# A change to a kernel

A Trainium2 kernel in raw Bass. Each change is traced through the code before it is run; then its result is given, and at the end why.

## The inputs

From the reference program:

~~~python
kernel_name = 'mk_seq_postln_d1_jaxref_r4_cb6094'
_drawn_inputs = setup_inputs
def setup_inputs(seed: int=0):
    np.random.seed(seed)
    _w = jnp.asarray
    def _L0_attn_setup():
        import jax, jax.numpy as jnp
        import numpy as np
        B, T, D = (4, 1024, 256)
        def _rmsnorm(y, w):
            return y * jax.lax.rsqrt(jnp.mean(y * y, axis=-1, keepdims=True) + 1e-06) * w
        key = jax.random.key(seed)
        ks = jax.random.split(key, 6)
        std = np.sqrt(2.0 / D).astype(np.float32)
        return {'x': jax.random.normal(ks[0], (B, T, D), dtype=jnp.float32), 'Wr': jax.random.normal(ks[1], (D, D), dtype=jnp.float32) * std, 'Wk': jax.random.normal(ks[2], (D, D), dtype=jnp.float32) * std, 'Wv': jax.random.normal(ks[3], (D, D), dtype=jnp.float32) * std, 'Wo': jax.random.normal(ks[4], (D, D), dtype=jnp.float32) * std, 'decay': jnp.ones((D,), dtype=jnp.float32) * 0.99, 'ln_w': jnp.ones((D,), dtype=jnp.float32)}
    _L0_attn_in = _L0_attn_setup()
    def _L0_ffn_setup():
        import jax, jax.numpy as jnp
        import numpy as np
        def _binarize(w):
            alpha = jax.lax.stop_gradient(jnp.mean(jnp.abs(w), axis=1, keepdims=True))
            bw = alpha * jnp.sign(w)
            return w + jax.lax.stop_gradient(bw - w)
        key = jax.random.key(seed)
        k1, k2, k3, k4, k5 = jax.random.split(key, 5)
        D, H = (256, 1024)
        x = jax.random.normal(k1, (64, 196, D), dtype=jnp.float32)
        w1 = jax.random.normal(k2, (H, D), dtype=jnp.float32) * 0.02
        b1 = jax.random.normal(k3, (H,), dtype=jnp.float32) * 0.02
        w2 = jax.random.normal(k4, (D, H), dtype=jnp.float32) * 0.02
        b2 = jax.random.normal(k5, (D,), dtype=jnp.float32) * 0.02
        return {'x': x, 'w1': w1, 'b1': b1, 'w2': w2, 'b2': b2}
    _L0_ffn_in = _L0_ffn_setup()
    _d = {'L0_attn_x': _L0_attn_in['x'], 'L0_attn_Wr': _L0_attn_in['Wr'], 'L0_attn_Wk': _L0_attn_in['Wk'], 'L0_attn_Wv': _L0_attn_in['Wv'], 'L0_attn_Wo': _L0_attn_in['Wo'], 'L0_attn_decay': _L0_attn_in['decay'], 'L0_attn_ln_w': _L0_attn_in['ln_w'], 'L0_ffn_w1': _L0_ffn_in['w1'], 'L0_ffn_b1': _L0_ffn_in['b1'], 'L0_ffn_w2': _L0_ffn_in['w2'], 'L0_ffn_b2': _L0_ffn_in['b2']}
    _x0 = _d['L0_attn_x']
    _d['L0_attn_x'] = jax.random.normal(jax.random.fold_in(jax.random.key(seed), 1), (8, 2048, 256), dtype=_x0.dtype)
    del _x0
    return _d
def setup_inputs(seed=0):
    import zlib
    import numpy as np
    out = dict(_drawn_inputs(seed))
    spreads = {'L0_attn_decay': (0.9900000095367432, 0.2), 'L0_attn_ln_w': (1.0, 0.2)}
    factors = {'L0_ffn_b1': 8.0, 'L0_ffn_b2': 2.923}
    for name, (base, spread) in spreads.items():
        noise = np.random.default_rng([zlib.crc32(name.encode()), seed]).standard_normal(out[name].shape)
        drawn = base * np.exp(spread * noise) if base else spread * noise
        out[name] = jnp.asarray(drawn.astype(out[name].dtype))
    for name, factor in factors.items():
        out[name] = (out[name] * factor).astype(out[name].dtype)
    return out
~~~

## The kernel

This version passes the check below. Parts that the changes do not touch are left out, as marked.

~~~python
import concourse.bass as bass
from concourse import mybir
from contextlib import ExitStack
P = 128
def postln_layer_kernel(nc, x, Wr, Wk, Wv, Wo, decay, ln_w, w1, b1, w2, b2, out):
    fp32, fp16, i32 = mybir.dt.float32, mybir.dt.float16, mybir.dt.int32
    ALU, ACT, AX = mybir.AluOpType, mybir.ActivationFunctionType, mybir.AxisListType
    RMAX = bass.bass_isa.ReduceOp.max
    B, T, D = x.shape
    H = w1.shape[0]
    CH = 512
    CPB = T // CH
    NCH = B * CPB
    TT = CH // P
    DC = D // P
# ... lines 16 to 22 stand in the diff
    CLIP_DEC = 1e-7
    x_v = x.rearrange("b (c tt p) d -> (b c) p tt d", c=CPB, p=P)
    out_v = out.rearrange("b (c tt p) d -> (b c) p tt d", c=CPB, p=P)
    ctx = ExitStack()
    with ctx:
        def sb(name, shape, dt=fp32):
            return ctx.enter_context(nc.sbuf_tensor(name, shape, dt))
        def sem(name):
            return ctx.enter_context(nc.semaphore(name))
        ident = sb("ident", [P, P])
        ident16 = sb("ident16", [P, P], fp16)
        ones_col = sb("ones_col", [P, 1])
# ... lines 35 to 41 stand in the diff
        b1c = sb("b1c", [P, HC])
        b2r = sb("b2r", [P, D])
        alpha2r = sb("alpha2r", [P, D])
        hid_scale = sb("hid_scale", [P, 1])
        decay_f = sb("decay_f", [P, DC, CH])
# ... lines 47 to 49 left out
        wo_in = sb("wo_in", [P, DC, D])
        w1_in = sb("w1_in", [P, HC, D])
        w2_in = sb("w2_in", [P, DC, H])
        w1_sgn = sb("w1_sgn", [P, HC, D], fp16)
        w2_sgn = sb("w2_sgn", [P, DC, H], fp16)
        steps = sb("steps", [P, T])
# ... lines 56 to 64 stand in the diff
        alpha2_sq = sb("alpha2_sq", [P, DC, P])
        x_in = [sb(f"x_in{n}", [P, TT, D]) for n in range(CPB)]
        x_max = sb("x_max", [P, CPB, 2])
        x_scl = sb("x_scl", [P, CPB, 5])
        x_hi = sb("x_hi", [P, DC, CH], fp16)
        x_lo = sb("x_lo", [P, DC, CH], fp16)
        r_tanh = sb("r_tanh", [P, DC, CH])
        k_sb = sb("k_sb", [P, DC, CH])
        kv = sb("kv", [P, DC, CH])
# ... lines 74 to 82 stand in the diff
        u_mv = sb("u_mv", [P, TT, 2])
        u_ve = sb("u_ve", [P, TT])
        u_rstd = sb("u_rstd", [P, TT])
        x1 = sb("x1", [P, TT, D])
        x1b = [sb(f"x1b{n}", [P, TT, D]) for n in range(2)]
        x1_hi = sb("x1_hi", [P, DC, CH], fp16)
        x1_lo = sb("x1_lo", [P, DC, CH], fp16)
        hid = sb("hid", [P, HC, CH])
        hid_hi = sb("hid_hi", [P, HC, CH], fp16)
        hid_lo = sb("hid_lo", [P, HC, CH], fp16)
        z = [sb(f"z{n}", [P, TT, D]) for n in range(2)]
        z_st = sb("z_st", [P, TT, 6])
        z_mv = sb("z_mv", [P, TT, 2])
        z_ve = sb("z_ve", [P, TT])
        z_rstd = sb("z_rstd", [P, TT])
# ... lines 98 to 103 stand in the diff
        ps_f = ctx.enter_context(nc.psum_tensor("ps_f", [P, 2, CH], fp32))
        ps_r = ctx.enter_context(nc.psum_tensor("ps_r", [P, 3, CH], fp32))
        ps_s = ctx.enter_context(nc.psum_tensor("ps_s", [P, CH], fp32))
        f1_bank = [ps_f[:, 0, :], ps_f[:, 1, :], ps_r[:, 2, :]]
        NF = len(f1_bank)
        proj_bank = [ps_o[:, 0, :], ps_o[:, 1, :], ps_f[:, 0, :]]
        o_tok = ps_o[:, :, :].rearrange("p a (b d) -> p (a b) d", d=D)
        s_proj_in, s_wo_in, s_w1_in, s_w2_in = (sem(n) for n in ("proj_in_s", "wo_in_s", "w1_in_s", "w2_in_s"))
        s_small_in = sem("small_in_s")
        s_zeroed, s_ident, s_const = sem("zeroed_s"), sem("ident_s"), sem("const_s")
        s_wmax, s_wamax = sem("wmax_s"), sem("wamax_s")
# ... lines 115 to 120 stand in the diff
        s_xamax = sem("xamax_s")
        s_xtmp = sem("xtmp_s")
# ... lines 123 to 131 stand in the diff
        s_stored = [sem(f"stored_s{n}") for n in range(2)]
        def stand_alone(eng):
            eng.sem_inc(s_passed[eng is nc.vector], 1)
        def steps_of(eng, prologue, step):
            prologue()
            with eng.Fori(0, B - 1) as b:
                for j in range(CPB):
                    step(b * CPB + j, b, j, NCH)
# ... lines 140 to 146 stand in the diff
        def _(sp):
            def load(c, b, j):
# ... lines 149 to 170 left out
        def _(pe):
# ... lines 172 to 182 left out
            def R(c, first, looped=True):
                pe.wait_ge(s_xh, c + 1)
                pe.wait_ge(s_xl, c + 1)
                for ec in range(DC):
                    for m in range(3):
# ... lines 188 to 196 left out
                        for w, xx in ((proj_hi, x_hi), (proj_hi, x_lo), (proj_lo, x_hi)):
                            for dc in range(DC):
                                last = nc.tensor.matmul(ps_r[:, m, :], w[:, m, dc, ec * P:(ec + 1) * P],
                                                        xx[:, dc, :], start=(n == 0), stop=(n == 3 * DC - 1))
# ... lines 201 to 221 stand in the diff
                if not first:
                    pe.wait_ge(s_gelu, HC * c)
                transposes(ps_f, x1, c).then_inc(s_t1, 1)
            def F1(c, left, first=False):
                pe.wait_ge(s_x1h, c + 1)
                pe.wait_ge(s_x1l, c + 1)
                for hc in range(HC):
# ... lines 229 to 234 left out
                    for dc in range(DC):
                        for n, xx in enumerate((x1_hi, x1_lo)):
                            last = nc.tensor.matmul(f1_bank[hc % NF], w1T[:, dc, hc * P:(hc + 1) * P],
                                                    xx[:, dc, :], start=(dc == 0 and n == 0),
                                                    stop=(dc == DC - 1 and n == 1))
                    last.then_inc(s_f1, 1)
            def F2(c, left):
# ... lines 242 to 247 stand in the diff
                        for n, hh in enumerate((hid_hi, hid_lo)):
                            last = nc.tensor.matmul(o_tok[:, tt, :], hh[:, hc, tt * P:(tt + 1) * P],
                                                    w2T[:, hc, :], start=(hc == 0 and n == 0),
                                                    stop=(hc == HC - 1 and n == 1))
                    if tt % 2:
                        last.then_inc(s_f2, 1)
# ... lines 254 to 294 left out
            def prologue():
# ... lines 296 to 299 left out
                O(0, 0)
                w2_transposes()
                R(1, False, looped=False)
# ... lines 303 to 323 stand in the diff
            def xh(c, j):
                act.wait_ge(s_tx, c + 1)
                act.wait_ge(s_xscl, c + 1)
                nc.scalar.activation(x_hi[:, :, :], ps_r[:, 0:DC, :], ACT.Copy,
                                     scale=x_scl[:, j, 0:1]).then_inc(s_xh, 1)
            def rk(c, j, ecs=range(DC)):
                for ec in ecs:
                    act.wait_ge(s_proj, 6 * c + 3 * ec + 1)
                    nc.scalar.activation(r_tanh[:, ec, :], ps_r[:, 0, :], ACT.Tanh,
                                         scale=x_scl[:, j, 2:3]).then_inc(s_rk, 1)
                    act.wait_ge(s_proj, 6 * c + 3 * ec + 2)
                    nc.scalar.activation(k_sb[:, ec, :], ps_r[:, 1, :], ACT.Copy,
                                         scale=x_scl[:, j, 3:4]).then_inc(s_rk, 1)
# ... lines 337 to 348 stand in the diff
                                         scale=f1_scale[:, hc:hc + 1]).then_inc(s_gelu, 1)
            def hh(c, part):
                act.wait_ge(s_gelu, HC * c + part.stop)
                nc.scalar.activation(hid_hi[:, part, :], hid[:, part, :], ACT.Copy,
                                     scale=hid_scale[:, :]).then_inc(s_hh, part.stop - part.start)
            act.dma_start(lnw_c[:, :], ln_w.rearrange("(c p) -> p c", p=P),
# ... lines 355 to 364 left out
            for n in range(3):
                act.wait_ge(s_setup_pe, n + 1)
                act.wait_ge(s_wscl, 1)
                nc.scalar.activation(proj_hi[:, n].rearrange("p c e -> p (c e)"), proj_bank[n], ACT.Copy,
                                     scale=w_scl[:, n:n + 1]).then_inc(s_proj_hi, 1)
            def clip_table():
                act.wait_ge(s_setup_a, 2)
                act.wait_ge(s_const, 1)
# ... lines 373 to 378 stand in the diff
                    nc.scalar.activation(abs_w1[:, hc, :], w1_in[:, hc, :], ACT.Abs,
                                         accum_out=alpha1[:, hc:hc + 1]).then_inc(s_alpha, 1)
            def alphas2():
                act.wait_ge(s_w2_in, 16)
                for dc in range(DC):
                    nc.scalar.activation(abs_w2[:, dc, :], w2_in[:, dc, :], ACT.Abs,
                                         accum_out=alpha2[:, dc:dc + 1]).then_inc(s_alpha, 1)
# ... lines 386 to 389 left out
            def w2_copies():
                act.wait_ge(s_setup_pe, 6)
                for half in range(2):
                    dst = w2T[:, half * 4:half * 4 + 4, :].rearrange("p a d -> p (a d)")
                    nc.scalar.activation(dst, ps_f[:, half, :].bitcast(fp16), ACT.Copy).then_inc(s_wcopy, 1)
            def prologue():
                xh(0, 0)
                clip_table()
# ... lines 398 to 405 stand in the diff
                xh(2, 2)
# ... lines 407 to 430 stand in the diff
            def xmax(c, b, j):
                dve.wait_ge(s_x_in[j], 16 * b + 16)
                nc.vector.tensor_reduce(x_max[:, j, 0:1], x_in[j][:, :, :], AX.XY, ALU.max,
                                        apply_absolute_value=True).then_inc(s_xmax, 1)
            def xl(c, j):
                dve.wait_ge(s_xh, c + 1)
                nc.vector.scalar_tensor_tensor(out=x_lo[:, :, :], in0=ps_r[:, 0:DC, :], scalar=x_scl[:, j, 0:1],
                                               in1=x_hi[:, :, :], op0=ALU.mult,
                                               op1=ALU.subtract).then_inc(s_xl, 1)
            def kvs(c, j, ec):
                dve.wait_ge(s_proj, 6 * c + 3 * ec + 3)
                dve.wait_ge(s_rk, 4 * c + 2 * ec + 2)
                nc.vector.scalar_tensor_tensor(out=kv[:, ec, :], in0=ps_r[:, 2, :], scalar=x_scl[:, j, 4:5],
                                               in1=k_sb[:, ec, :], op0=ALU.mult,
                                               op1=ALU.mult).then_inc(s_kv, 1)
            def scans(c, j, ec):
                dve.wait_ge(s_kvg, 2 * c + ec + 1)
                first = state[(j + 1) % 2][:, ec, CH - 1:CH] if j % CPB else 0.0
                nc.vector.tensor_tensor_scan(state[j % 2][:, ec, :], decay_f[:, ec, :], kvg[:, ec, :], first,
                                             ALU.mult, ALU.add).then_inc(s_scan, 1)
                dve.wait_ge(s_scan, 2 * c + ec + 1)
# ... lines 452 to 463 stand in the diff
                                                   op1=ALU.add).then_inc(s_u, 1)
                for tt in range(TT):
                    dve.wait_ge(s_u, TT * c + tt + 1)
                    nc.vector.bn_stats(u_st[:, tt, :], u[:, tt, :]).then_inc(s_ust, 1)
                dve.wait_ge(s_ust, TT * c + TT)
                stand_alone(dve)
                for tt in range(TT):
                    nc.vector.bn_aggr(u_mv[:, tt, :], u_st[:, tt, :]).then_inc(s_umv, 1)
            def norm1(c):
                dve.wait_ge(s_urstd, c + 1)
                for tt in range(TT):
                    nc.vector.tensor_scalar(x1[:, tt, :], u[:, tt, :], u_mv[:, tt, 0:1], u_rstd[:, tt:tt + 1],
                                            ALU.subtract, ALU.mult).then_inc(s_x1, 1)
            def x1l(c):
                dve.wait_ge(s_x1h, c + 1)
# ... lines 479 to 491 stand in the diff
                                            ALU.mult).then_inc(s_zmul, 1)
            def zstats(c, j):
                for tt in range(TT):
                    dve.wait_ge(s_zadd, 2 * c + tt // 2 + 1)
                    nc.vector.bn_stats(z_st[:, tt, :], z[j % 2][:, tt, :]).then_inc(s_zst, 1)
                dve.wait_ge(s_zst, TT * c + TT)
                stand_alone(dve)
                for tt in range(TT):
                    nc.vector.bn_aggr(z_mv[:, tt, :], z_st[:, tt, :]).then_inc(s_zmv, 1)
            def norm2(c, b, j):
                dve.wait_ge(s_zrstd, c + 1)
                dve.wait_ge(s_stored[j % 2], 16 * (2 * b + j // 2) + 16)
                for tt in range(TT):
                    nc.vector.tensor_scalar(z_out[j % 2][:, tt, :], z[j % 2][:, tt, :], z_mv[:, tt, 0:1],
                                            z_rstd[:, tt:tt + 1], ALU.subtract, ALU.mult).then_inc(s_zout, 1)
            chain = sem("dve_setup_chain")
            done = [0]
            def link(ins):
                done[0] += 1
                ins.then_inc(chain, 1)
                dve.wait_ge(chain, done[0])
# ... lines 513 to 526 left out
            for n in range(3):
                dve.wait_ge(s_proj_hi, n + 1)
                nc.vector.scalar_tensor_tensor(out=proj_lo[:, n].rearrange("p c e -> p (c e)"), in0=proj_bank[n],
                                               scalar=w_scl[:, n:n + 1],
                                               in1=proj_hi[:, n].rearrange("p c e -> p (c e)"), op0=ALU.mult,
                                               op1=ALU.subtract).then_inc(s_setup_ev, 1)
                if n == 0:
                    xl(0, 0)
            def decay_rows():
                dve.wait_ge(s_const, 1)
# ... lines 537 to 547 stand in the diff
                link(nc.vector.tensor_scalar(dst[:, :, :], src[:, :, :], 0.0, None, ALU.is_lt))
                nc.vector.scalar_tensor_tensor(out=dst[:, :, :], in0=src[:, :, :], scalar=0.0, in1=dst[:, :, :],
                                               op0=ALU.is_gt, op1=ALU.subtract).then_inc(s_sgn, 1)
            def hidden_bound():
                dve.wait_ge(s_alpha, HC + DC)
# ... lines 553 to 566 stand in the diff
                                                   ALU.mult)
                last.then_inc(s_setup_v, 1)
            def alpha_rows():
                dve.wait_ge(s_setup_pe, 7)
                nc.vector.tensor_copy(alpha2r[:, :], ps_r[:, 2, 0:D]).then_inc(s_alpha, 1)
                dve.wait_ge(s_alpha, HC + DC + 1)
# ... lines 573 to 630 stand in the diff
            def scales(c, j):
                pool.wait_ge(s_xmax, c + 1)
                stand_alone(pool)
                nc.gpsimd.partition_all_reduce(x_max[:, j, 1:2], x_max[:, j, 0:1], P, RMAX).then_inc(s_xamax, 1)
                pool.wait_ge(s_xamax, c + 1)
                stand_alone(pool)
                nc.gpsimd.tensor_scalar(x_scl[:, j, 1:2], x_max[:, j, 1:2], TINY, 1.0 / TOP, ALU.max,
                                        ALU.mult).then_inc(s_xtmp, 1)
                pool.wait_ge(s_xtmp, c + 1)
                nc.gpsimd.tensor_tensor(x_scl[:, j, 0:1], x_scl[:, j, 1:2], neg_one[:, :], ALU.pow)
                nc.gpsimd.tensor_tensor(x_scl[:, j, 2:5], w_inv[:, :],
                                        x_scl[:, j, 1:2].to_broadcast([P, 3]), ALU.mult).then_inc(s_xscl, 1)
            def gate(c, j, ecs=range(DC)):
                for ec in ecs:
# ... lines 645 to 656 stand in the diff
                nc.gpsimd.tensor_scalar(u_ve[:, :], u_mv[:, :, 1], EPS_LN, 1.0, ALU.add, ALU.mult).then_inc(s_uve, 1)
                pool.wait_ge(s_uve, c + 1)
                nc.gpsimd.tensor_tensor(u_rstd[:, :], u_ve[:, :], neg_half[:, :], ALU.pow).then_inc(s_urstd, 1)
            def add_b2(c, j):
                pool.wait_ge(s_x1, TT * c + TT)
# ... lines 662 to 667 stand in the diff
                    pool.wait_ge(s_zmul, 2 * c + half + 1)
                    part = z[j % 2][:, 2 * half:2 * half + 2, :]
                    nc.gpsimd.tensor_tensor(part, part, x1b[j % 2][:, 2 * half:2 * half + 2, :],
                                            ALU.add).then_inc(s_zadd, 1)
            def root_z(c):
                pool.wait_ge(s_zmv, TT * c + TT)
                stand_alone(pool)
                nc.gpsimd.tensor_scalar(z_ve[:, :], z_mv[:, :, 1], EPS_LN, 1.0, ALU.add, ALU.mult).then_inc(s_zve, 1)
                pool.wait_ge(s_zve, c + 1)
                nc.gpsimd.tensor_tensor(z_rstd[:, :], z_ve[:, :], neg_half[:, :], ALU.pow).then_inc(s_zrstd, 1)
            nc.gpsimd.memset(ident[:, :], 0.0).then_inc(s_zeroed, 1)
            nc.gpsimd.memset(ident16[:, :], 0.0).then_inc(s_zeroed, 1)
            nc.gpsimd.memset(ones_col[:, :], 1.0)
# ... lines 681 to 686 stand in the diff
                                        pattern=[[-1, P]], channel_multiplier=1).then_inc(s_ident, 1)
            nc.gpsimd.memset(log_clip[:, :], LOG_CLIP)
            nc.gpsimd.iota(steps[:, :], [[1, T]], base=0, channel_multiplier=0,
                           allow_small_or_imprecise_dtypes=True).then_inc(s_const, 1)
            pool.wait_ge(s_wmax, 3)
            nc.gpsimd.partition_all_reduce(w_amax[:, 0:3], w_max[:, 0:3], P, RMAX).then_inc(s_wamax, 1)
            def prologue():
# ... lines 694 to 727 stand in the diff
_INS = ['L0_attn_x', 'L0_attn_Wr', 'L0_attn_Wk', 'L0_attn_Wv', 'L0_attn_Wo', 'L0_attn_decay', 'L0_attn_ln_w',
        'L0_ffn_w1', 'L0_ffn_b1', 'L0_ffn_w2', 'L0_ffn_b2']
# ... lines 730 to 748 left out
~~~

## The check

Each version is built for the chip and then run in the instruction-level simulator with its race detector on. The run must end, and the outputs must be finite and agree with the reference within bounds. A version can fail by a data race, a semaphore race, a deadlock, NaN or inf, wrong values, a read of memory that it has not written, or a refusal by the build. The simulator fills memory that was never written with NaN and refuses most reads of bytes that still belong to an earlier tile.

## Change 1, to the kernel above

~~~diff
--- before.py
+++ after.py
@@ -16,7 +16,9 @@
     HC = H // P
     TOP = 16384.0
     X1S = 2048.0
+    YTOP = 32768.0
     HTOP = 32768.0
+    TINY_ROOT = 1e-15
     TINY = 1e-30
     EPS_RMS, EPS_LN = 1e-6, 1e-5
     CLIP_SCALE, LOG_CLIP = 1e-10, 23.025850929940457
@@ -35,7 +37,9 @@
         ones_sq = sb("ones_sq", [P, P])
         proj_hi = sb("proj_hi", [P, 3, DC, D], fp16)
         proj_lo = sb("proj_lo", [P, 3, DC, D], fp16)
-        woT = sb("woT", [P, DC, D])
+        wo_hi = sb("wo_hi", [P, DC, D], fp16)
+        wo_lo = sb("wo_lo", [P, DC, D], fp16)
+        wo_inv = sb("wo_inv", [P, 1])
         w1T = sb("w1T", [P, DC, H], fp16)
         w2T = sb("w2T", [P, HC, D], fp16)
         f1_scale = sb("f1_scale", [P, HC])
@@ -56,9 +60,10 @@
         lnw_c = sb("lnw_c", [P, DC])
         dec_c = sb("dec_c", [P, 3, DC])
         log_clip = sb("log_clip", [P, 1])
-        w_max = sb("w_max", [P, 4])
-        w_amax = sb("w_amax", [P, 4])
-        w_scl = sb("w_scl", [P, 4])
+        w_max = sb("w_max", [P, 6])
+        w_amax = sb("w_amax", [P, 6])
+        w_scl = sb("w_scl", [P, 6])
+        lnw_scl = sb("lnw_scl", [P, DC])
         alpha1 = sb("alpha1", [P, HC])
         alpha2 = sb("alpha2", [P, DC])
         hid_bound = sb("hid_bound", [P, 2, HC])
@@ -74,9 +79,16 @@
         kvg = sb("kvg", [P, DC, CH])
         state = [sb(f"state{n}", [P, DC, CH]) for n in range(2)]
         y = sb("y", [P, DC, CH])
+        y_hi = sb("y_hi", [P, DC, CH], fp16)
+        y_lo = sb("y_lo", [P, DC, CH], fp16)
+        y_norm = sb("y_norm", [P, 2, DC])
+        y_q = sb("y_q", [P, 2])
+        y_scl = sb("y_scl", [P, 1])
+        y_inv = sb("y_inv", [P, 2])
         y_sq = sb("y_sq", [P, DC, CH])
         y_sqs = sb("y_sqs", [P, CH])
         ms = sb("ms", [P, TT])
+        root = sb("root", [P, TT])
         rms = sb("rms", [P, TT])
         u = sb("u", [P, TT, D])
         u_st = sb("u_st", [P, TT, 6])
@@ -98,6 +110,7 @@
         z_out = [sb(f"z_out{n}", [P, TT, D]) for n in range(2)]
         neg_one = sb("neg_one", [P, 1])
         neg_half = sb("neg_half", [P, TT])
+        half_one = sb("half_one", [P, 1])
         abs_w1 = hid[:, 0:HC // 2, :].rearrange("p a (b d) -> p (a b) d", d=D)
         abs_w2 = hid[:, HC // 2:HC, :].rearrange("p (c a) t -> p c (a t)", c=DC)
         ps_o = ctx.enter_context(nc.psum_tensor("ps_o", [P, 2, CH], fp32))
@@ -115,6 +128,7 @@
         s_setup_pe, s_setup_ev, s_setup_v, s_setup_a = (sem(n) for n in ("setup_pe", "setup_ev", "setup_v", "setup_a"))
         s_sgn, s_wcopy, s_ready = sem("sgn_s"), sem("wcopy_s"), sem("weights_ready_s")
         s_winv, s_wscl, s_proj_hi, s_alpha, s_clip = sem("winv_s"), sem("wscl_s"), sem("proj_hi_s"), sem("alpha_s"), sem("clip_s")
+        s_lnw, s_wo_hi = sem("lnw_s"), sem("wo_hi_s")
         s_passed = [sem("passed_pool_s"), sem("passed_dve_s")]
         s_x_in = [sem(f"x_in_s{n}") for n in range(CPB)]
         s_xmax, s_xscl = sem("xmax_s"), sem("xscl_s")
@@ -123,9 +137,13 @@
         s_tx, s_xh, s_xl = sem("tx_s"), sem("xh_s"), sem("xl_s")
         s_proj, s_rk, s_kv, s_kvg = sem("proj_s"), sem("rk_s"), sem("kv_s"), sem("kvg_s")
         s_scan, s_y, s_ysq, s_ysqs = sem("scan_s"), sem("y_s"), sem("ysq_s"), sem("ysqs_s")
+        s_ynorm, s_yq, s_yq2, s_yscl, s_yinv, s_yinv2, s_yh, s_yl = (sem(n) for n in (
+            "ynorm_s", "yq_s", "yq2_s", "yscl_s", "yinv_s", "yinv2_s", "yh_s", "yl_s"))
+        s_sums, s_root = sem("sums_s"), sem("root_s")
         s_o, s_ms, s_rms, s_u = sem("o_s"), sem("ms_s"), sem("rms_s"), sem("u_s")
         s_ust, s_umv, s_uve, s_urstd = sem("ust_s"), sem("umv_s"), sem("uve_s"), sem("urstd_s")
         s_x1, s_x1b, s_t1, s_x1h, s_x1l = sem("x1_s"), sem("x1b_s"), sem("t1_s"), sem("x1h_s"), sem("x1l_s")
+        s_hh_odd = sem("hh_odd_s")
         s_f1, s_gelu, s_hh, s_hl = sem("f1_s"), sem("gelu_s"), sem("hh_s"), sem("hl_s")
         s_f2, s_zmul, s_zadd = sem("f2_s"), sem("zmul_s"), sem("zadd_s")
         s_zst, s_zmv, s_zve, s_zrstd, s_zout = sem("zst_s"), sem("zmv_s"), sem("zve_s"), sem("zrstd_s"), sem("zout_s")
@@ -140,7 +158,7 @@
             for j in range(CPB):
                 step((B - 1) * CPB + j, B - 1, j, CPB - j)
         def tile_groups(left):
-            n = HC // 2 if left > 2 else 2
+            n = HC // 2 if left > 2 else 1
             return [slice(h, h + n) for h in range(0, HC, n)]
         block = ctx.enter_context(nc.Block())
         @block.sync
@@ -201,21 +219,26 @@
                                 n += 1
                         last.then_inc(s_proj, 1)
             def O(c, k):
-                pe.wait_ge(s_y, 2 * c + 2)
+                pe.wait_ge(s_ysqs, c + 1)
+                if k:
+                    pe.wait_ge(s_ms, c)
+                for tt in range(TT):
+                    last = nc.tensor.matmul(ps_s[:, tt:tt + 1], y_sqs[:, tt * P:(tt + 1) * P], ones_col[:, :],
+                                            start=True, stop=True)
+                last.then_inc(s_sums, 1)
+                pe.wait_ge(s_yh, c + 1)
+                pe.wait_ge(s_yl, c + 1)
                 if k >= 2:
                     pe.wait_ge(s_zmul, 2 * c - 2)
                 elif k == 1:
                     pe.wait_ge(s_u, TT)
                 for tt in range(TT):
+                    n = 0
                     for dc in range(DC):
-                        nc.tensor.matmul(o_tok[:, tt, :], y[:, dc, tt * P:(tt + 1) * P], woT[:, dc, :],
-                                         start=(dc == 0), stop=(dc == DC - 1))
-                pe.wait_ge(s_ysqs, c + 1)
-                if k:
-                    pe.wait_ge(s_ms, c)
-                for tt in range(TT):
-                    last = nc.tensor.matmul(ps_s[:, tt:tt + 1], y_sqs[:, tt * P:(tt + 1) * P], ones_col[:, :],
-                                            start=True, stop=True)
+                        for yy, w in ((y_hi, wo_hi), (y_hi, wo_lo), (y_lo, wo_hi)):
+                            last = nc.tensor.matmul(o_tok[:, tt, :], yy[:, dc, tt * P:(tt + 1) * P], w[:, dc, :],
+                                                    start=(n == 0), stop=(n == 3 * DC - 1))
+                            n += 1
                 last.then_inc(s_o, 1)
             def T1(c, first):
                 pe.wait_ge(s_x1, TT * c + TT)
@@ -242,6 +265,8 @@
                 if left > 1:
                     pe.wait_ge(s_u, TT * c + 2 * TT)
                 for tt in range(TT):
+                    if tt == TT - 1 and left > 1:
+                        T1(c + 1, False)
                     for hc in range(HC):
                         if tt == 0:
                             pe.wait_ge(s_hl, HC * c + hc + 1)
@@ -303,21 +328,19 @@
                 TX(2, 0, 2)
                 pe.wait_ge(s_wcopy, 4)
                 T1(0, True)
-                O(1, 1)
                 alpha_row()
                 F1(0, NCH, first=True)
+                O(1, 1)
             def step(i, b, j, left):
                 if left > 2:
                     R(i + 2, False)
                 F2(i, left)
-                if left > 1:
-                    T1(i + 1, False)
                 if left > 3:
                     TX(i + 3, b + (j + 3) // CPB, (j + 3) % CPB)
-                if left > 2:
-                    O(i + 2, 2)
                 if left > 1:
                     F1(i + 1, left - 1)
+                if left > 2:
+                    O(i + 2, 2)
             steps_of(pe, prologue, step)
         @block.scalar
         def _(act):
@@ -337,12 +360,16 @@
             def ysq(c):
                 for ec in range(DC):
                     act.wait_ge(s_y, 2 * c + ec + 1)
-                    nc.scalar.activation(y_sq[:, ec, :], y[:, ec, :], ACT.Square).then_inc(s_ysq, 1)
+                    nc.scalar.activation(y_sq[:, ec, :], y[:, ec, :], ACT.Square,
+                                         accum_out=y_norm[:, 0, ec:ec + 1]).then_inc(s_ysq, 1)
+            def yh(c):
+                act.wait_ge(s_yscl, c + 1)
+                nc.scalar.activation(y_hi[:, :, :], y[:, :, :], ACT.Copy, scale=y_scl[:, :]).then_inc(s_yh, 1)
             def x1h(c):
                 act.wait_ge(s_t1, c + 1)
                 nc.scalar.activation(x1_hi[:, :, :], ps_f[:, :, :], ACT.Copy, scale=X1S).then_inc(s_x1h, 1)
-            def gelu(c):
-                for hc in range(HC):
+            def gelu(c, tiles=range(HC)):
+                for hc in tiles:
                     act.wait_ge(s_f1, HC * c + hc + 1)
                     nc.scalar.activation(hid[:, hc, :], f1_bank[hc % NF], ACT.Gelu,
                                          bias=b1c[:, hc:hc + 1],
@@ -373,6 +400,12 @@
                 for dc in range(DC):
                     nc.scalar.activation(clip_g[:, dc, :], steps[:, :], ACT.Exp, bias=log_clip[:, :],
                                          scale=dec_c[:, 2, dc:dc + 1]).then_inc(s_setup_a, 1)
+            def wo_split_hi():
+                act.wait_ge(s_setup_pe, 4)
+                act.wait_ge(s_lnw, 1)
+                for dc in range(DC):
+                    nc.scalar.activation(wo_hi[:, dc, :], ps_s[:, dc * D:(dc + 1) * D], ACT.Copy,
+                                         scale=lnw_scl[:, dc:dc + 1]).then_inc(s_wo_hi, 1)
             def alphas1():
                 act.wait_ge(s_w1_in, 16)
                 for hc in range(HC):
@@ -398,8 +431,10 @@
                 rk(0, 0)
                 xh(1, 1)
                 alphas1()
+                wo_split_hi()
                 w1_copies()
                 ysq(0)
+                yh(0)
                 alphas2()
                 w2_copies()
                 rk(1, 1)
@@ -407,24 +442,31 @@
                 x1h(0)
                 act.wait_ge(s_ready, 1)
                 ysq(1)
-                gelu(0)
+                gelu(0, range(2))
+                yh(1)
+                gelu(0, range(2, HC))
                 act.wait_ge(s_ready, 2)
+                for part in tile_groups(NCH):
+                    hh(0, part)
             def step(i, b, j, left):
-                parts = tile_groups(left)
-                for part in parts[:-1]:
-                    hh(i, part)
-                if left > 2:
-                    rk(i + 2, (j + 2) % CPB, (0,))
-                hh(i, parts[-1])
-                if left > 2:
-                    rk(i + 2, (j + 2) % CPB, (1,))
+                if left > 2:
+                    rk(i + 2, (j + 2) % CPB)
                     ysq(i + 2)
                 if left > 1:
                     x1h(i + 1)
+                if left > 2:
+                    yh(i + 2)
                 if left > 3:
                     xh(i + 3, (j + 3) % CPB)
-                if left > 1:
+                if left > 3:
                     gelu(i + 1)
+                    for part in tile_groups(left - 1):
+                        hh(i + 1, part)
+                elif left > 1:
+                    for part in tile_groups(left - 1):
+                        gelu(i + 1, range(part.start, part.stop))
+                        if left > 2 or part.start % 2 == 0:
+                            hh(i + 1, part)
             steps_of(act, prologue, step)
         @block.vector
         def _(dve):
@@ -452,12 +494,18 @@
                 nc.vector.scalar_tensor_tensor(out=y[:, ec, :], in0=r_tanh[:, ec, :], scalar=1.0,
                                                in1=state[j % 2][:, ec, :], op0=ALU.add,
                                                op1=ALU.mult).then_inc(s_y, 1)
+            def yl(c):
+                dve.wait_ge(s_yh, c + 1)
+                nc.vector.scalar_tensor_tensor(out=y_lo[:, :, :], in0=y[:, :, :], scalar=y_scl[:, :],
+                                               in1=y_hi[:, :, :], op0=ALU.mult,
+                                               op1=ALU.subtract).then_inc(s_yl, 1)
             def mean_sq(c):
-                dve.wait_ge(s_o, c + 1)
+                dve.wait_ge(s_sums, c + 1)
                 nc.vector.tensor_scalar(ms[:, :], ps_s[:, 0:TT], 1.0 / D, 4.0 * EPS_RMS, ALU.mult,
                                         ALU.add).then_inc(s_ms, 1)
             def residual1(c, j):
                 dve.wait_ge(s_rms, c + 1)
+                dve.wait_ge(s_o, c + 1)
                 for tt in range(TT):
                     nc.vector.scalar_tensor_tensor(out=u[:, tt, :], in0=o_tok[:, tt, :], scalar=rms[:, tt:tt + 1],
                                                    in1=x_in[j][:, tt, :], op0=ALU.mult,
@@ -479,13 +527,18 @@
                 nc.vector.scalar_tensor_tensor(out=x1_lo[:, :, :], in0=ps_f[:, :, :], scalar=X1S,
                                                in1=x1_hi[:, :, :], op0=ALU.mult,
                                                op1=ALU.subtract).then_inc(s_x1l, 1)
-            def hl(c, part):
-                dve.wait_ge(s_hh, HC * c + part.stop)
+            def hl(c, part, n=None):
+                if n is None:
+                    dve.wait_ge(s_hh, HC * c + part.stop)
+                elif n % 2 == 0:
+                    dve.wait_ge(s_hh, HC * c + n // 2 + 1)
+                else:
+                    dve.wait_ge(s_hh_odd, n // 2 + 1)
                 nc.vector.scalar_tensor_tensor(out=hid_lo[:, part, :], in0=hid[:, part, :], scalar=hid_scale[:, :],
                                                in1=hid_hi[:, part, :], op0=ALU.mult,
                                                op1=ALU.subtract).then_inc(s_hl, part.stop - part.start)
-            def zmul(c, j):
-                for half in range(2):
+            def zmul(c, j, halves=range(2)):
+                for half in halves:
                     dve.wait_ge(s_f2, 2 * c + half + 1)
                     nc.vector.tensor_tensor(z[j % 2][:, 2 * half:2 * half + 2, :], o_tok[:, 2 * half:2 * half + 2, :],
                                             alpha2r[:, :].unsqueeze(1).to_broadcast([P, 2, D]),
@@ -537,11 +590,26 @@
                 for dc in range(DC):
                     nc.vector.tensor_scalar(decay_f[:, dc, :], steps[:, 0:CH], 0.0, dec_c[:, 1, dc:dc + 1],
                                             ALU.mult, ALU.add)
-            def wo():
-                dve.wait_ge(s_setup_pe, 4)
-                for dc in range(DC):
-                    last = nc.vector.tensor_scalar(woT[:, dc, :], ps_s[:, dc * D:(dc + 1) * D], lnw_c[:, dc:dc + 1],
-                                                   None, ALU.mult)
+            def wo_maxima():
+                dve.wait_ge(s_wo_in, 16)
+                nc.vector.tensor_reduce(w_max[:, 3:4], wo_in[:, :, :], AX.XY, ALU.max,
+                                        apply_absolute_value=True).then_inc(s_wmax, 1)
+                nc.vector.tensor_reduce(w_max[:, 4:5], lnw_c[:, :], AX.X, ALU.max,
+                                        apply_absolute_value=True).then_inc(s_wmax, 1)
+            def wo_scale():
+                dve.wait_ge(s_wamax, 2)
+                link(nc.vector.tensor_scalar_max(w_max[:, 3:5], w_amax[:, 3:5], TINY_ROOT))
+                link(nc.vector.tensor_scalar(w_max[:, 3:4], w_max[:, 3:4], w_max[:, 4:5], 1.0 / TOP, ALU.mult,
+                                             ALU.mult))
+                nc.vector.tensor_copy(wo_inv[:, :], w_max[:, 3:4])
+                link(nc.vector.reciprocal(w_scl[:, 3:4], w_max[:, 3:4]))
+                nc.vector.tensor_scalar(lnw_scl[:, :], lnw_c[:, :], w_scl[:, 3:4], None, ALU.mult).then_inc(s_lnw, 1)
+            def wo_split_lo():
+                for dc in range(DC):
+                    dve.wait_ge(s_wo_hi, dc + 1)
+                    last = nc.vector.scalar_tensor_tensor(out=wo_lo[:, dc, :], in0=ps_s[:, dc * D:(dc + 1) * D],
+                                                          scalar=lnw_scl[:, dc:dc + 1], in1=wo_hi[:, dc, :],
+                                                          op0=ALU.mult, op1=ALU.subtract)
                 last.then_inc(s_setup_v, 1)
             def sign(src, dst, landed):
                 dve.wait_ge(landed, 16)
@@ -553,14 +621,14 @@
                 link(nc.vector.scalar_tensor_tensor(out=hid_bound[:, 0, :], in0=b1c[:, :], scalar=-1.0,
                                                     in1=b1c[:, :], op0=ALU.mult, op1=ALU.max))
                 link(nc.vector.tensor_tensor(hid_bound[:, 1, :], hid_bound[:, 0, :], alpha1[:, :], ALU.add))
-                nc.vector.tensor_reduce(w_max[:, 3:4], hid_bound[:, 1, :], AX.X, ALU.max).then_inc(s_wmax, 1)
+                nc.vector.tensor_reduce(w_max[:, 5:6], hid_bound[:, 1, :], AX.X, ALU.max).then_inc(s_wmax, 1)
                 nc.vector.tensor_scalar_mul(f1_scale[:, :], alpha1[:, :], 1.0 / (D * X1S)).then_inc(s_ready, 1)
             def hidden_scale():
-                dve.wait_ge(s_wamax, 2)
-                link(nc.vector.tensor_scalar_max(w_max[:, 3:4], w_amax[:, 3:4], TINY))
-                link(nc.vector.reciprocal(w_scl[:, 3:4], w_max[:, 3:4]))
-                nc.vector.tensor_scalar_mul(hid_scale[:, :], w_scl[:, 3:4], HTOP).then_inc(s_ready, 1)
-                link(nc.vector.tensor_scalar(alpha2[:, :], alpha2[:, :], w_max[:, 3:4], 1.0 / (H * HTOP), ALU.mult,
+                dve.wait_ge(s_wamax, 3)
+                link(nc.vector.tensor_scalar_max(w_max[:, 5:6], w_amax[:, 5:6], TINY))
+                link(nc.vector.reciprocal(w_scl[:, 5:6], w_max[:, 5:6]))
+                nc.vector.tensor_scalar_mul(hid_scale[:, :], w_scl[:, 5:6], HTOP).then_inc(s_ready, 1)
+                link(nc.vector.tensor_scalar(alpha2[:, :], alpha2[:, :], w_max[:, 5:6], 1.0 / (H * HTOP), ALU.mult,
                                              ALU.mult))
                 for dc in range(DC):
                     last = nc.vector.tensor_scalar(alpha2_sq[:, dc, :], ones_sq[:, :], alpha2[:, dc:dc + 1], None,
@@ -573,58 +641,75 @@
             def prologue():
                 decay_rows()
                 xmax(1, 0, 1)
+                wo_maxima()
                 for dc in range(DC):
                     dve.wait_ge(s_setup_a, 3 + dc)
                     nc.vector.tensor_scalar_min(clip_g[:, dc, :], clip_g[:, dc, :], 1.0).then_inc(s_clip, 1)
                 kvs(0, 0, 0)
-                sign(w1_in, w1_sgn, s_w1_in)
                 kvs(0, 0, 1)
-                wo()
+                wo_scale()
                 scans(0, 0, 0)
                 scans(0, 0, 1)
+                sign(w1_in, w1_sgn, s_w1_in)
                 xl(1, 1)
+                wo_split_lo()
+                yl(0)
+                mean_sq(0)
+                residual1(0, 0)
                 sign(w2_in, w2_sgn, s_w2_in)
-                mean_sq(0)
+                norm1(0)
                 xmax(2, 0, 2)
-                residual1(0, 0)
                 kvs(1, 1, 0)
                 hidden_bound()
-                norm1(0)
                 scans(1, 1, 0)
                 kvs(1, 1, 1)
+                scans(1, 1, 1)
                 x1l(0)
-                scans(1, 1, 1)
                 hidden_scale()
+                alpha_rows()
+                yl(1)
+                xl(2, 2)
                 xmax(3, 0, 3)
-                xl(2, 2)
                 mean_sq(1)
-                alpha_rows()
+                hl(0, tile_groups(NCH)[0])
             def step(i, b, j, left):
                 if left > 1:
                     residual1(i + 1, (j + 1) % CPB)
+                parts = tile_groups(left)
+                if left > 2:
+                    kvs(i + 2, (j + 2) % CPB, 0)
+                    hl(i, parts[1])
+                    scans(i + 2, (j + 2) % CPB, 0)
+                    kvs(i + 2, (j + 2) % CPB, 1)
+                if left > 1:
+                    norm1(i + 1)
+                if left > 2:
+                    scans(i + 2, (j + 2) % CPB, 1)
+                zmul(i, j, (0,))
                 if left > 4:
                     xmax(i + 4, b + 1, j)
-                parts = tile_groups(left)
-                for part in parts[:-1]:
-                    hl(i, part)
-                if left > 2:
-                    kvs(i + 2, (j + 2) % CPB, 0)
-                hl(i, parts[-1])
-                if left > 1:
-                    norm1(i + 1)
-                if left > 2:
-                    scans(i + 2, (j + 2) % CPB, 0)
-                    kvs(i + 2, (j + 2) % CPB, 1)
-                    scans(i + 2, (j + 2) % CPB, 1)
-                zmul(i, j)
                 if left > 1:
                     x1l(i + 1)
-                zstats(i, j)
+                if left > 2:
+                    yl(i + 2)
+                zmul(i, j, (1,))
                 if left > 3:
                     xl(i + 3, (j + 3) % CPB)
+                zstats(i, j)
+                if left == 3:
+                    for part in tile_groups(left - 1)[:4]:
+                        hl(i + 1, part)
+                if left == 2:
+                    for n, part in enumerate(tile_groups(left - 1)):
+                        hl(i + 1, part, n)
+                norm2(i, b, j)
                 if left > 2:
                     mean_sq(i + 2)
-                norm2(i, b, j)
+                if left > 3:
+                    hl(i + 1, tile_groups(left - 1)[0])
+                if left == 3:
+                    for part in tile_groups(left - 1)[4:]:
+                        hl(i + 1, part)
             steps_of(dve, prologue, step)
         @block.gpsimd
         def _(pool):
@@ -645,12 +730,31 @@
                     pool.wait_ge(s_kv, 2 * c + ec + 1)
                     nc.gpsimd.tensor_tensor(kvg[:, ec, :], kv[:, ec, :], clip_g[:, ec, j * CH:(j + 1) * CH],
                                             ALU.mult).then_inc(s_kvg, 1)
+            def y_scale(c):
+                pool.wait_ge(s_ysq, 2 * c + 2)
+                stand_alone(pool)
+                nc.gpsimd.partition_all_reduce(y_norm[:, 1, :], y_norm[:, 0, :], P, RMAX).then_inc(s_ynorm, 1)
+                pool.wait_ge(s_ynorm, c + 1)
+                nc.gpsimd.tensor_tensor(y_q[:, 0:1], y_norm[:, 1, 0:1], y_norm[:, 1, 1:2], ALU.add).then_inc(s_yq, 1)
+                pool.wait_ge(s_yq, c + 1)
+                stand_alone(pool)
+                nc.gpsimd.tensor_scalar(y_q[:, 1:2], y_q[:, 0:1], 1.0 / YTOP ** 2, TINY, ALU.mult,
+                                        ALU.max).then_inc(s_yq2, 1)
+                pool.wait_ge(s_yq2, c + 1)
+                nc.gpsimd.tensor_tensor(y_scl[:, :], y_q[:, 1:2], neg_half[:, 0:1], ALU.pow).then_inc(s_yscl, 1)
+                nc.gpsimd.tensor_tensor(y_inv[:, 0:1], y_q[:, 1:2], half_one[:, :], ALU.pow).then_inc(s_yinv, 1)
+                pool.wait_ge(s_yinv, c + 1)
+                nc.gpsimd.tensor_tensor(y_inv[:, 1:2], y_inv[:, 0:1], wo_inv[:, :], ALU.mult).then_inc(s_yinv2, 1)
             def ysqs(c):
                 pool.wait_ge(s_ysq, 2 * c + 2)
                 nc.gpsimd.tensor_tensor(y_sqs[:, :], y_sq[:, 0, :], y_sq[:, 1, :], ALU.add).then_inc(s_ysqs, 1)
             def root_rms(c):
                 pool.wait_ge(s_ms, c + 1)
-                nc.gpsimd.tensor_tensor(rms[:, :], ms[:, :], neg_half[:, :], ALU.pow).then_inc(s_rms, 1)
+                nc.gpsimd.tensor_tensor(root[:, :], ms[:, :], neg_half[:, :], ALU.pow).then_inc(s_root, 1)
+                pool.wait_ge(s_root, c + 1)
+                pool.wait_ge(s_yinv2, c + 1)
+                nc.gpsimd.tensor_tensor(rms[:, :], root[:, :], y_inv[:, 1:2].to_broadcast([P, TT]),
+                                        ALU.mult).then_inc(s_rms, 1)
             def root_u(c):
                 pool.wait_ge(s_umv, TT * c + TT)
                 stand_alone(pool)
@@ -662,6 +766,10 @@
                 nc.gpsimd.tensor_tensor(x1b[j % 2][:, :, :], x1[:, :, :],
                                         b2r[:, :].unsqueeze(1).to_broadcast([P, TT, D]),
                                         ALU.add).then_inc(s_x1b, 1)
+            def hh_odd(c, part):
+                pool.wait_ge(s_gelu, HC * c + part.stop)
+                nc.gpsimd.tensor_scalar(hid_hi[:, part, :], hid[:, part, :], hid_scale[:, :], 1.0, ALU.mult,
+                                        ALU.mult).then_inc(s_hh_odd, 1)
             def zadd(c, j):
                 pool.wait_ge(s_x1b, c + 1)
                 for half in range(2):
@@ -681,6 +789,7 @@
             nc.gpsimd.memset(ones_sq[:, :], 1.0)
             nc.gpsimd.memset(neg_half[:, :], -0.5)
             nc.gpsimd.memset(neg_one[:, :], -1.0)
+            nc.gpsimd.memset(half_one[:, :], 0.5)
             pool.wait_ge(s_zeroed, 2)
             for m in (ident, ident16):
                 nc.gpsimd.affine_select(out=m[:, :], in_=m[:, :], compare_op=ALU.not_equal, fill=1.0, base=0,
@@ -694,34 +803,42 @@
                 pool.wait_ge(s_winv, 1)
                 scales(0, 0)
                 scales(1, 1)
+                pool.wait_ge(s_wmax, 5)
+                nc.gpsimd.partition_all_reduce(w_amax[:, 3:5], w_max[:, 3:5], P, RMAX).then_inc(s_wamax, 1)
                 pool.wait_ge(s_clip, DC)
                 gate(0, 0)
+                pool.wait_ge(s_lnw, 1)
+                y_scale(0)
                 ysqs(0)
-                scales(2, 2)
                 root_rms(0)
                 root_u(0)
+                scales(2, 2)
                 gate(1, 1, (0,))
-                pool.wait_ge(s_wmax, 4)
-                nc.gpsimd.partition_all_reduce(w_amax[:, 3:4], w_max[:, 3:4], P, RMAX).then_inc(s_wamax, 1)
+                pool.wait_ge(s_wmax, 6)
+                nc.gpsimd.partition_all_reduce(w_amax[:, 5:6], w_max[:, 5:6], P, RMAX).then_inc(s_wamax, 1)
                 gate(1, 1, (1,))
+                y_scale(1)
+                add_b2(0, 0)
                 ysqs(1)
                 scales(3, 3)
-                add_b2(0, 0)
                 root_rms(1)
             def step(i, b, j, left):
                 if left > 1:
                     root_u(i + 1)
                 if left > 2:
-                    gate(i + 2, (j + 2) % CPB, (0,))
+                    gate(i + 2, (j + 2) % CPB)
                 if left > 1:
                     add_b2(i + 1, j + 1)
                 if left > 2:
-                    gate(i + 2, (j + 2) % CPB, (1,))
+                    y_scale(i + 2)
                     ysqs(i + 2)
                 zadd(i, j)
                 if left > 4:
                     scales(i + 4, j)
                 root_z(i)
+                if left == 2:
+                    for part in tile_groups(left - 1)[1::2]:
+                        hh_odd(i + 1, part)
                 if left > 2:
                     root_rms(i + 2)
             steps_of(pool, prologue, step)
~~~

### Trace

1. Hunks in order.
- Constants: YTOP and TINY_ROOT.
- Buffers: `woT` becomes fp16 `wo_hi`/`wo_lo`, and `wo_inv`, `lnw_scl`, `y_hi`, `y_lo`, `y_norm`, `y_q`, `y_scl`, `y_inv`, `root`, `half_one` are new. `w_max`, `w_amax` and `w_scl` grow to 6 columns.
- Semaphores for each new stage. `tile_groups` gives 1-tile groups when left<=2.
- PE: O does sums first (`s_sums`), then split products into `o_tok`. T1(c+1) sits inside F2 before tt=3, and O follows F1.
- ACT: `accum_out`, `yh`, `wo_split_hi` and a new order, with hh moved to the end of the previous step.
- DVE: `yl`, `wo_maxima`, `wo_scale`, `wo_split_lo`, a three-way `hl` wait and a new order.
- Pool: `y_scale`, a multiply in `root_rms`, `hh_odd`, a new order.

2. SBUF space. Large tensors per partition, assuming `clip_g` 16384 and `proj_in` 6144 (declarations left out, sizes implied by use):
- identities and ones_sq 1280, proj 6144, wo 2048, w1T/w2T 8192, rows 2048: 19712.
- decay_f, clip_g, proj_in: 46336. Weight inputs 18432, signs 8192, steps 8192, alpha2_sq 1024: 82176.
- x_in 16384, x_hi/lo 4096, r_tanh/k/kv/kvg 16384, states 8192: 127232.
- y 4096, y_hi/lo 4096, y_sq 4096, y_sqs 2048, u 4096, x1 4096, x1b 8192, x1_hi/lo 4096: 162048.
- hid 16384, hid_hi/lo 16384, z 8192, z_out 8192: 211200.

Small tensors at 32-byte padding add about 1376, giving 212576 against 212992 (the roughly 208 KiB of the Trainium skill's SBUF page). It fits, tightly.

3. Scaling. `y_norm` holds per-channel sums of squares, and the reduction then the add give a bound on max y². With `y_scl = q^-0.5` and `q = bound/32768²`, |y·y_scl| <= 32768, inside fp16. `wo_inv = wmax·lnmax/16384`, `w_scl` is its reciprocal, and `rms = root·y_inv·wo_inv` undoes both. The dropped product is lo·lo. Values hold.

4. Is `y_hi` overwritten while O(c-1) reads it? At step i, ACT runs `x1h(i+1)` before `yh(i+2)`, and x1h waits `s_t1 >= i+2`. T1(i+1) follows O(i+1) on PE, whose matmuls complete in program order. Closed. For `y_lo`, `yl(i+2)` waits `s_yh`, behind the same point. In the prologue, yh(1) follows x1h(0), hence O(0).

5. `y`, `y_scl`, `y_sq`.
- `scans(i+2)` rewrites `y` after `yl(i+1)` on DVE, which waited on yh(i+1); ysq(i+1) precedes that on ACT.
- `y_scale(c)` waits `s_ysq 2c+2`; ysq(c) follows yh(c-1) on ACT and needs scans(c), which follows yl(c-1).
- `y_sq` is rewritten by ysq(i+2) only after `s_y`, after gate(i+2), which Pool issues after ysqs(i+1), each Q7 core working FIFO on its own partitions.

The cross-core reduction waits `s_ysq`, and its consumer waits `s_ynorm`.

6. Last chunks, HC=8, NCH=32.
- left=4, i=28: ACT does hh(29) in groups of 4; DVE hl(29, part 0) waits 8·29+4, and the next step's `parts[1]` waits 8·29+8.
- left=3, i=29: ACT alternates gelu and hh for chunk 30 in eight single tiles; DVE does `[:4]`, norm2, mean_sq, `[4:]`, all waiting 240+stop.
- left=2, i=30: ACT does hh on tiles 0,2,4,6, so `s_hh` reaches 249..252, and hl with even n waits 248+n//2+1, which matches. Pool's `hh_odd` on 1,3,5,7 gives 1..4, and odd n waits n//2+1.

`s_hl` reaches 256 in tile order for F2(31). `hid_hi` reuse is behind F1(31), which follows F2(30). `hh_odd` reads SBUF only. Closed.

7. Deadlock in a middle step. PE issues R(i+2), F2(i) tt 0..2, T1(i+1), tt 3, TX(i+3), F1(i+1), O(i+2). T1 needs norm1(i+1), which DVE issues before `zmul(i, j, (0,))`, and norm1 needs root_u, first on Pool. x1l needs x1h, then yl needs y_scale, after add_b2 and ysq. zmul half 1 needs tt=3, which needs only T1. xl(i+3) needs TX. mean_sq(i+2) needs O's sums, after F1; F1 needs x1l and gelu. O's `s_zmul >= 2c-2` is zmul(i), already issued. hl(i+1) comes last. No cycle.

8. Prologue. wo_scale needs wamax 2, from Pool after scales(1) and `s_wmax >= 5`; both maxima are issued before. sign(w1) follows scans(0), needing gate(0) only. O(0) needs yl(0), before sign(w2), and w2_transposes follows O(0). alpha_rows precedes yl(1), which needs gelu on two F1(0) tiles. O(1) follows F1(0) while mean_sq(1) is late on DVE. Consistent.

9. `ps_s` is shared by the Wo transposes and O(0)'s sums. O itself has no wait that covers `wo_split_lo` ahead of its sums; the required `s_setup_v` wait must precede `O(0, 0)`, in lines left out. `wo_split_lo` makes the same increment as `wo` did, after reading `ps_s` and after seeing both `s_wo_hi`, so such a wait covers both weights and bank.

10. Within `ps_s`: ACT reads columns 0..255, increments `s_wo_hi`, then reads 256..511, while DVE's dc=0 waits only `s_wo_hi >= 1`. Could ACT dc=1 and DVE dc=0 overlap? Both halves lie in one 2 KiB bank on every quadrant, and no wait orders them. The Trainium skill's PSUM page says that read with read on one bank and quadrant collides on silicon. No bytes are written there, so no memory race in the usual sense exists. In time, DVE reaches this point after two scans, sign(w1) and xl(1,1), while ACT has xh(1,1) and the alphas1 passes first. Overlap is possible and not certain.

11. `wo_maxima` reads `lnw_c` after waiting `s_wo_in` alone. Its load is on ACT's queue; DVE's setup waits (513-526) are left out. `decay_rows` also uses small loaded data with only `s_const`, which suggests an earlier wait for small inputs, but this is unseen.

12. T1 inside F2: `ps_f` is rewritten after `s_gelu >= 8(i+1)`, and F2's groups are whole per tt. `x1` is rewritten by norm1(i+1) after x1l(i) and after root_u(i+1), which follows add_b2(i) on Pool. Closed.

13. Weighing: counts, ordering and arithmetic close. The riskiest new access is the paired read of `ps_s` by ACT and DVE, two reads with only half their order given by `dve.wait_ge(s_wo_hi, dc + 1)`. If the detector counts reads against reads in a bank, it would be B. Next come the unseen small-input wait and the tight SBUF sum. The forecast is a pass, with B as the main alternative.

Verdict before the run: it passes the check (chance of passing: 64 in 100).

### Result

The version failed with a data race.

~~~text
PsumBankConflict: PSUM bank conflict (core 0): DVE READ(ps_s) and the earlier Activation READ(ps_s) both use PSUM bank 7, partitions 0-31, and nothing orders them: the earlier instruction is Activation instruction #27 and engine DVE is only synchronized with Activation instructions through #26.
Prior Instruction I-2145 : ACT Activation out=[dt.float16@wo_hi_set+256:[[512, 128], [1, 256]]] in=[dt.float32@ps_s_set+256:[[512, 128], [1, 256]], 0, dt.float32@lnw_scl_set+1:[[2, 128], [1, 1]], 0] func=ActivationFunctionType.Copy  update:S[wo_hi_s]++1
Current Instruction I-2699 : DVE TensorScalarPtr wait:S[wo_hi_s]>=1 out=[dt.float16@wo_lo_set:[[512, 128], [1, 256]]] in=[dt.float32@ps_s_set:[[512, 128], [1, 256]], dt.float32@lnw_scl_set:[[2, 128], [1, 1]], dt.float16@wo_hi_set:[[512, 128], [1, 256]]] op0=AluOpType.mult reverse0=False op1=AluOpType.subtract reverse1=False apply_transpose=False is_tensor_scalar_addr=False is_scalar_tensor_tensor=True is_tensor_tensor_scan=False negate_second_output=False 
~~~

## Trying a fix

Step 10 found this fault. The message's Activation instruction #27 is the `wo_hi` copy at dc=1, reading `ps_s` from column 256; the DVE read is `wo_split_lo` at dc=0, whose wait `s_wo_hi` >= 1 covers only #26. The first DVE read has to wait for both copies, a count of DC.

~~~diff
--- before.py
+++ after.py
@@ -606,6 +606,6 @@
                 nc.vector.tensor_scalar(lnw_scl[:, :], lnw_c[:, :], w_scl[:, 3:4], None, ALU.mult).then_inc(s_lnw, 1)
             def wo_split_lo():
-                for dc in range(DC):
-                    dve.wait_ge(s_wo_hi, dc + 1)
+                dve.wait_ge(s_wo_hi, DC)
+                for dc in range(DC):
                     last = nc.vector.scalar_tensor_tensor(out=wo_lo[:, dc, :], in0=ps_s[:, dc * D:(dc + 1) * D],
                                                           scalar=lnw_scl[:, dc:dc + 1], in1=wo_hi[:, dc, :],
~~~

Both ACT reads of bank 7 now finish before DVE's first, and `wo_split_hi` issues its two increments without waiting on DVE between them, so no deadlock arises. Counts and space stay unchanged. A second fault may still be hidden, since the run stopped in the prologue: the new orders of `y_scale`, `hl` and `hh_odd`, or the shared reads elsewhere in PSUM. The trace closes most of these, which leaves a pass somewhat more likely than not. Chance of passing: 73 in 100.

The patched version passed the check.

The run confirms the hoisted `dve.wait_ge(s_wo_hi, DC)`: the conflict is gone, and no other fault that the check can see was behind it, though the patched version was not run on a chip. The patch cures the fault and keeps the change whole. It gives up the overlap of the first `wo_lo` pass with the second `wo_hi` copy, which is the very overlap that one shared bank forbids.

## Why change 1 failed

The deciding rule is on the Trainium skill's PSUM page: two different engines on one bank and 32-partition quadrant collide, reads against reads included, and disjoint columns do not help. Before the change, `wo()` had DVE alone read Wo out of this bank, so the pair arose with the split.

A chip would be harmed if the two reads overlap in time: that page measured `PSUM_COLLISION` (status 1004) and wrong data in colliding ScalarE and VectorE reads. Whether this pair overlaps on a chip was not tested.

The trace in hindsight. Step 10 found the exact pair, bank and missing order, then set it aside: "No bytes are written there, so no memory race in the usual sense exists." The page cited in that step counts reads against reads, and the result files this bank conflict as a data race. Whether the two "overlap" on one schedule was also beside the point: the message reports only that nothing orders them. Step 13 repeats the error with "counts, ordering and arithmetic close", although step 10 had left this pair unordered, and forecasts a pass.

Step 9 stands: in the failing version the first trip of `wo_split_lo` starts on one `s_wo_hi`, but its increment comes after the second trip, which has seen both, so a wait on it covers both weights and the bank.

To carry over. When a change splits a PSUM evacuation between ScalarE and VectorE, check that every access of one engine to a bank and quadrant is ordered, one way or the other, against every access of the other engine there, even for reads of disjoint columns. A wait for the first engine's read of one slice does not order the second engine's read against the first engine's read of the next slice.
